# A change to a kernel

A Trainium2 kernel in raw Bass. Each change is traced through the code before it is run; then its result is given, and at the end why.

## The inputs

From the reference program:

~~~python
kernel_name = 'mk_adaln_d2_jaxref_r8_752cd1'
~~~

The reference program's inputs, by name, type and shape:

~~~text
L0_attn_x: float32 [4, 256, 256]
L0_attn_Wq: float32 [256, 2048]
L0_attn_Wk: float32 [256, 2048]
L0_attn_Wv: float32 [256, 2048]
L0_attn_Wz: float32 [256, 2048]
L0_attn_Wa: float32 [256, 16]
L0_attn_Wb: float32 [256, 16]
L0_attn_conv_q_w: float32 [2048, 4]
L0_attn_conv_k_w: float32 [2048, 4]
L0_attn_conv_v_w: float32 [2048, 4]
L0_attn_norm_w: float32 [2048]
L0_attn_Wout: float32 [2048, 256]
L0_ffn_lut: float32 [16]
L0_ffn_gate_idx: int32 [688, 256]
L0_ffn_up_idx: int32 [688, 256]
L0_ffn_down_idx: int32 [256, 688]
L0_c: float32 [4, 256]
L0_wmod: float32 [256, 1536]
L1_attn_wq_codes: float32 [256, 2048]
L1_attn_wq_scales: float32 [8, 2048]
L1_attn_bq: float32 [2048]
L1_attn_wk_codes: float32 [256, 2048]
L1_attn_wk_scales: float32 [8, 2048]
L1_attn_bk: float32 [2048]
L1_attn_wv_codes: float32 [256, 2048]
L1_attn_wv_scales: float32 [8, 2048]
L1_attn_bv: float32 [2048]
L1_attn_wo_codes: float32 [2048, 256]
L1_attn_wo_scales: float32 [64, 256]
L1_attn_bo: float32 [256]
L1_ffn_norm_w: float32 [256]
L1_ffn_gate_w: float32 [32, 256]
L1_ffn_w13: float32 [32, 256, 256]
L1_ffn_w2: float32 [32, 128, 256]
L1_ffn_shared_gate_w: float32 [256, 128]
L1_ffn_shared_up_w: float32 [256, 128]
L1_ffn_shared_down_w: float32 [128, 256]
L1_c: float32 [4, 256]
L1_wmod: float32 [256, 1536]
~~~

## The kernel

This version passes the check below. Parts that the changes do not touch are left out, as marked.

~~~python
from contextlib import ExitStack
import concourse.bass as bass
from concourse import mybir
ALU = mybir.AluOpType
ACT = mybir.ActivationFunctionType
AX = mybir.AxisListType
F32 = mybir.dt.float32
I32 = mybir.dt.int32
U32 = mybir.dt.uint32
P = 128
B, S, D = 4, 256, 256
T = B * S
KC = D // P
NT = T // P
H, HD, TAPS = 16, 128, 4
PAD = TAPS - 1
BAND = T + B * PAD
INTER, LUT = 688, 16
MT = -(-INTER // P)
# ... lines 20 to 25 stand in the diff
EW = 3 * D
# ... lines 27 to 33 stand in the diff
    ctx = ExitStack()
    named = {}
    def sg(name):
        if name not in named:
            named[name] = ctx.enter_context(nc.semaphore(name))
# ... lines 39 to 45 stand in the diff
        return ctx.enter_context(nc.sbuf_tensor(name, [P, cols], dt))[:, :]
    with ctx:
        psum = ctx.enter_context(nc.psum_tensor("psum", [P, 8 * 512], F32))[:, :]
        def bank(i, n=512):
            return psum[:, i * 512:i * 512 + n]
        x_t, h_t, G = sb("x_t", KC * T), sb("h_t", KC * T), sb("G", H * T)
        cst, par_in = sb("cst", C_ALL), sb("par_in", M_ALL)
        lut_w = sb("lut_w", LUTC)
        ident, ones, inv_d = cst[:, C_ID:C_ID + P], cst[:, C_ONE:C_ONE + P], cst[:, C_INV:C_INV + P]
# ... lines 55 to 66 stand in the diff
        stat, rstd, neg_half = few(NT), few(NT), few(2 * NT)
        ct = [few(KC * B), few(KC * B)]
# ... lines 69 to 78 stand in the diff
            for n in sizes:
                v.append(arena[:, o:o + n])
                o += n
# ... lines 82 to 97 stand in the diff
            T, T, T, T, T, T, 512, 512, 4 * 512, QKV, QKV, QKV, QKV, QKV, QKV, H * D, H * D)
        q_sb, k_sb, v_sb, prob, code, scl, w1 = [q0, q1], [k0, k1], [v0, v1], [p0, p1], [code0, code1], [scl0, scl1], [w10, w11]
        (xr, we0, we1, cb0, cb1, sg0, sg1, aa0, aa1, ov, code_t, oh, lg, ex, mk, eqs, pos, tot, m8, mi, mif) = carve(
# ... lines 101 to 107 stand in the diff
            return v.rearrange("p (b s) -> p b s", b=B)
        def by_tile(v, n=P):
            return v.rearrange("p (i t) -> p i t", t=n)
        def over_cols(v, n):
            return v.unsqueeze(2).broadcast_to([P, v.shape[1], n])
        def over_tiles(v, n):
            return v.unsqueeze(1).broadcast_to([P, n, v.shape[1]])
# ... lines 115 to 117 left out
        SA, CA, GA, SB_, CB, GB = range(6)
        block = ctx.enter_context(nc.Block())
        def mean_pe(pe, tag):
            for n in range(2):
                for k in range(KC):
# ... lines 123 to 135 stand in the diff
                i = nc.tensor.matmul(bank(4 + n), ones, ln_b[:, n * 512:n * 512 + 512], start=True, stop=True)
            i.then_inc(norm(tag, "spread")[0], 1)
        def square_act(act, tag, src, ready):
            act.wait_ge(*norm(*ready))
            nc.scalar.activation(ln_sq, src, ACT.Square).then_inc(norm(tag, "sq")[0], 1)
        def centre_dve(dve, tag):
            dve.wait_ge(*norm(tag, "mean"))
            for k in range(KC):
# ... lines 144 to 151 stand in the diff
                .then_inc(norm(tag, "diag")[0], 1)
        def rstd_pool(pool, tag):
            pool.wait_ge(*norm(tag, "stat"))
            nc.gpsimd.tensor_tensor(rstd, stat, neg_half[:, 0:NT], ALU.pow).then_inc(norm(tag, "rstd")[0], 1)
        def modulate_dve(dve, tag, l, w_shift, w_scale):
            dve.wait_ge(*norm(tag, "spread"))
            for k in range(KC):
                i = nc.vector.tensor_tensor(chunk(ln_c, k), chunk(ln_c, k), psum[:, 4 * 512:4 * 512 + T], ALU.mult)
            i.then_inc(norm(tag, "scaled")[0], 1)
            dve.wait_ge(*norm(tag, "scaled"))
            for k in range(KC):
                for b in range(B):
                    c = slice(k * T + b * S, k * T + b * S + S)
                    i = nc.vector.tensor_scalar(h_t[:, c], ln_c[:, c], modv(l, w_scale, k, b), modv(l, w_shift, k, b),
                                                ALU.mult, ALU.add)
            i.then_inc(norm(tag, "out")[0], 1)
        def layer_norm_dve(dve, tag, l, w_shift, w_scale):
            centre_dve(dve, tag)
            stat_dve(dve, tag, 1e-5)
            diag_dve(dve, tag)
            modulate_dve(dve, tag, l, w_shift, w_scale)
        def layer_norm_pe(pe, tag):
            mean_pe(pe, tag)
            var_pe(pe, tag)
            spread_pe(pe, tag)
# ... lines 177 to 185 left out
        def slot(i):
            return psum[:, i * T:i * T + T]
# ... lines 188 to 206 left out
        def since(h, n):
            return not isinstance(h, int) or h >= n
        def evens(h):
            return min(h + 1, H) if isinstance(h, int) else h + 1
        @block.sync
# ... lines 212 to 251 stand in the diff
                turn(2 * i, i, 0, True)
# ... lines 253 to 261 stand in the diff
                sp.dma_start(code[par], a["qkv_codes"][h]).then_inc(sg(f"a1_w{par}"), 16)
# ... lines 263 to 271 left out
            with sp.Fori(0, H // 2 - 1) as i:
                for par in range(2):
                    sp.wait_ge(sg("a1_wmul"), 2 * i + par + 1)
# ... lines 275 to 290 stand in the diff
            load_e(NE - 1, 0)
            for k in range(KC):
                sp.wait_ge(sg("y_out"), k + 1)
                sp.dma_start(out[:, k * T:(k + 1) * T], chunk(x_t, k)).then_inc(sg("out_written"), 16)
# ... lines 295 to 302 stand in the diff
                        i = nc.tensor.matmul(bank(6 + l)[:, f * B:f * B + B],
                                             wmod[l][:, k * 6 * D + f * P:k * 6 * D + f * P + P],
                                             ct[l][:, k * B:k * B + B], start=(k == 0), stop=(k == KC - 1))
# ... lines 306 to 312 stand in the diff
                for k in range(KC):
# ... lines 314 to 329 left out
            def turn(h, hh, par, st):
                def w(j, k):
                    return wh[par][:, (j * KC + k) * P:(j * KC + k) * P + P]
                if 1 in st:
                    pe.wait_ge(sg(f"a0_w{par}"), 16 * (hh + 1))
                    if since(h, 1):
                        pe.wait_ge(sg("a0_silu_v"), h)
# ... lines 337 to 342 stand in the diff
                    for i in range(NT):
                        t = nc.tensor.transpose(s_block(i), sz[par][:, i * P:i * P + P], ident)
                    t.then_inc(sg("a0_gT"), 1)
                if 1 in st:
# ... lines 347 to 359 stand in the diff
                    for i in range(NT):
# ... lines 361 to 378 left out
                if 1 in st:
# ... lines 380 to 389 stand in the diff
                    pe.wait_ge(sg("a0_v_tok"), h)
                    pe.wait_ge(sg("a0_silu_z"), evens(h))
# ... lines 392 to 399 left out
                    m.then_inc(sg("a0_o"), 1)
# ... lines 401 to 407 stand in the diff
                        for h in range(H):
# ... lines 409 to 412 left out
            spread_pe(pe, "r0")
# ... lines 414 to 420 stand in the diff
                for o in range(KC):
# ... lines 422 to 425 left out
            for m in range(MT):
# ... lines 427 to 429 left out
                project(slot(0), lambda k: lut_w[:, k * INTER + m * P:k * INTER + m * P + r], r).then_inc(sg("f_g"), 1)
# ... lines 431 to 523 left out
            nc.tensor.matmul(bank(2)[:, 0:NT * E], ones, mk, start=True, stop=True).then_inc(sg("moe_count"), 1)
            pe.wait_ge(sg("moe_oh"), 1)
            for t in range(NT):
                i = nc.tensor.matmul(bank(3)[0:1, 0:E], tok_id[:, t:t + 1], oh[:, t * E:t * E + E], start=(t == 0), stop=(t == NT - 1))
# ... lines 528 to 540 stand in the diff
                    for n in range(2):
                        for k in range(KC):
# ... lines 543 to 549 stand in the diff
                        i = nc.tensor.matmul(bank(4 + 2 * m + n), we[par][:, 2 * D + m * P:2 * D + m * P + P],
                                             aa[par][:, n * 512:n * 512 + 512], start=first, stop=last, skip_group_check=True)
# ... lines 552 to 566 stand in the diff
            for l in range(2):
                nc.scalar.activation(ct[l], ct[l], ACT.Silu).then_inc(sg("silu_c"), 1)
# ... lines 569 to 571 left out
            nc.scalar.activation(b_sb, psum[0:H, 2 * 512:2 * 512 + T], ACT.Copy).then_inc(sg("b_sb"), 1)
            def turn(h, hh, par, st):
                def cw(w, j):
                    return par_in[:, bass.ds(M_CW + (w * H + h) * TAPS + j, 1)]
                def silu_and_tap(w, s, dst):
# ... lines 577 to 584 left out
                            act.wait_ge(sg("a0_vT"), h - 1)
# ... lines 586 to 591 stand in the diff
                    if not since(h, 1):
# ... lines 593 to 595 left out
                if 3 in st:
                    act.wait_ge(sg("a0_gT"), h - 1)
                    nc.scalar.activation(G[:, bass.ds((h - 2) * T, T)], psum[:, 4 * 512:4 * 512 + T], ACT.Copy,
                                         scale=par_in[:, bass.ds(M_NW + h - 2, 1)]).then_inc(sg("a0_gT_sb"), 1)
                if 1 in st:
                    silu_and_tap(1, "k", ck)
                    silu_and_tap(2, "v", cv[par])
                    for s in "qk":
# ... lines 604 to 606 left out
                        nc.scalar.activation(sqr[s], c_[s], ACT.Square).then_inc(sg("a0_sq_" + s), 1)
# ... lines 608 to 610 left out
                    nc.scalar.activation(sz[par], slot(1), ACT.Silu).then_inc(sg("a0_silu_z"), 1)
                    act.wait_ge(sg("a0_ab"), h + 1)
                    nc.scalar.activation(gate, gate, ACT.Tanh, scale=0.5).then_inc(sg("a0_tanh"), 1)
                if 2 in st:
# ... lines 615 to 625 stand in the diff
            square_act(act, "n1", ln_c, ("n1", "centred"))
            for m in range(MT):
# ... lines 628 to 631 left out
                nc.scalar.activation(gsb[0:r, :], slot(0)[0:r, :], ACT.Silu).then_inc(sg("f_silu"), 1)
            square_act(act, "n2", ln_c, ("n2", "centred"))
            def turn1(h, hh, par, st):
                old = 1 - par
                def expo(b):
# ... lines 637 to 642 left out
                    for i in range(2):
                        e = nc.scalar.activation(prob[b % 2][:, i * S:i * S + S], bank(4 + b % 2)[:, i * S:i * S + S], ACT.Exp,
                                                 bias=nmax[:, 2 * b + i:2 * b + i + 1], scale=SCALE,
                                                 accum_out=rsum[:, 2 * b + i:2 * b + i + 1])
# ... lines 647 to 678 left out
            def expert(e, par):
# ... lines 680 to 682 left out
                nc.scalar.activation(sgl[par], slot(0), ACT.Silu).then_inc(sg("moe_silu"), 1)
# ... lines 684 to 687 left out
                expert(2 * i + 1, 1)
# ... lines 689 to 695 stand in the diff
                nc.vector.tensor_copy(mod[l], bank(6 + l)[:, 0:6 * n]).then_inc(done, 1)
# ... lines 697 to 713 left out
                i.then_inc(done, 1)
# ... lines 715 to 726 stand in the diff
                    for j in range(1, TAPS):
                        if j > 1:
                            dve.wait_ge(sg("a0_conv_" + s), 3 * h + j - 1)
                        nc.vector.scalar_tensor_tensor(by_batch(dst), by_batch(u[s])[:, :, j:j + S],
# ... lines 731 to 786 stand in the diff
                i = nc.vector.tensor_tensor(chunk(ln_c, k), slot(k), rb, ALU.mult)
# ... lines 788 to 927 left out
            dve.wait_ge(sg("moe_down"), NE)
            nc.vector.tensor_tensor(ln_c, psum[:, 4 * 512:8 * 512], h_t, ALU.add).then_inc(sg("y3"), 1)
            dve.wait_ge(sg("y3"), 1)
            residual_dve(dve, "y_out", 1, GB, ln_c)
# ... lines 932 to 943 stand in the diff
            def turn(h, hh, par, st):
                def blocks(t):
                    return by_tile(t[:, 0:T])
                def seams(t):
# ... lines 948 to 963 stand in the diff
                    pool.wait_ge(sg("a0_b"), 16 * (h + 1))
                    nc.gpsimd.tensor_tensor(seams(gate), by_batch(gate[:, 0:T])[:, :, P:P + PAD],
                                            over_cols(a_head.rearrange("p (b j) -> p b j", j=2)[:, :, 0], PAD),
                                            ALU.mult).then_inc(sg("a0_ab_seam"), 1)
                    pool.wait_ge(sg("a0_ab_seam"), h + 1)
                    nc.gpsimd.tensor_tensor(blocks(gate), blocks(gate), over_cols(a_head, P), ALU.mult).then_inc(sg("a0_ab"), 1)
                    for j, s in enumerate("qk"):
                        pool.wait_ge(sg("a0_conv_" + s), 3 * h + 3)
                        if since(h, 1):
# ... lines 973 to 1010 stand in the diff
            rstd_pool(pool, "n2")
            def weights(h, par, hh):
                pool.wait_ge(sg(f"a1_w{par}"), 80 * (hh + 1))
                if since(h, 2):
                    pool.wait_ge(sg("a1_v"), h - 1)
                nc.gpsimd.tensor_tensor(w1[par], code[par], scl[par], ALU.mult).then_inc(sg("a1_wmul"), 1)
# ... lines 1017 to 1028 left out
def kernel(**inputs):
# ... lines 1030 to 1033 left out
    def rows(w):
        return np.ascontiguousarray(w.reshape(-1, P, w.shape[1]).transpose(1, 0, 2)).reshape(P, -1)
    def heads(ws):
        return np.ascontiguousarray(np.stack([w.reshape(KC, P, H, HD) for w in ws]).transpose(3, 2, 0, 1, 4)).reshape(H, P, -1)
# ... lines 1038 to 1040 left out
    d_, s_ = np.arange(P), np.arange(S)
# ... lines 1042 to 1044 left out
    seam_lag = P + np.arange(PAD)[None, :] - d_[:, None]
    cst = np.concatenate([
# ... lines 1047 to 1053 stand in the diff
    down = np.zeros((MT * P, D), np.int32)
# ... lines 1055 to 1062 left out
    arrays = {
# ... lines 1064 to 1067 left out
        "par_in": np.concatenate(
            [x[f"L0_attn_conv_{j}_w"].reshape(H, P, TAPS).transpose(1, 0, 2).reshape(P, -1) for j in "qkv"]
            + [per_head(x["L0_attn_norm_w"]), rows(x["L0_attn_Wa"]), rows(x["L0_attn_Wb"])]
# ... lines 1071 to 1077 stand in the diff
        "qkv_scales": np.ascontiguousarray(qkv_scales.transpose(3, 2, 0, 1, 4)).reshape(H, 4, QKV),
# ... lines 1079 to 1092 left out
~~~

## The check

Each version is built for the chip and then run in the instruction-level simulator with its race detector on. The run must end, and the outputs must be finite and agree with the reference within bounds. A version can fail by a data race, a semaphore race, a deadlock, NaN or inf, wrong values, a read of memory that it has not written, or a refusal by the build. The simulator fills memory that was never written with NaN and refuses most reads of bytes that still belong to an earlier tile.

## Change 1, to the kernel above

~~~diff
--- before.py
+++ after.py
@@ -20,6 +20,8 @@
 UPC = KC * INTER
 LUTC = 2 * UPC + MT * D
 LW = LUTC // H
+LTURN = LUT // 2
+LPRE = 4 * LW
 E, TOPK, CAP = 32, 4, 256
 NE = E + 1
 QKV = 3 * KC * P
@@ -27,7 +29,8 @@
 SCALE = float(HD) ** -0.5
 assert LW * H == LUTC and HD == P
 C_ID, C_ONE, C_INV, C_STRICT, C_MASK, C_SEAM, C_COS, C_SIN, C_IOTA, C_TOK = 0, 128, 256, 384, 512, 640, 643, 899, 1155, 1187
-C_ALL = 1195
+C_SEL = 1195
+C_ALL = C_SEL + 4 * NT - 1
 M_CW, M_NW, M_WA, M_WB, M_BQKV, M_BO, M_RMS, M_GW = 0, 192, 208, 240, 272, 320, 322, 324
 M_ALL = 324 + KC * E
 def build(nc, a, out, b_rows, code_rows):
@@ -39,7 +42,7 @@
         return named[name]
     def norm(tag, step):
         order = [t for t in ("n0", "r0", "n1", "n2", "n3", "n4")
-                 if t not in {"mean": "r0 n4", "centred": "r0 n4", "scaled": "r0 n4", "out": "r0 n4", "sq": "r0", "var": "r0"}
+                 if t not in {"mean": "r0 n4", "centred": "r0 n4", "scaled": "r0 n4", "out": "r0 n4", "sq": "r0", "var": "r0", "rows": "r0", "rows_sb": "r0"}
                  .get(step, "").split()]
         return sg("norm_" + step), order.index(tag) + 1
     def sb(name, cols, dt=F32):
@@ -55,12 +58,12 @@
         strict, mask, seam = cst[:, C_STRICT:C_STRICT + P], cst[:, C_MASK:C_MASK + P], cst[:, C_SEAM:C_SEAM + PAD]
         cos_t, sin_t = cst[:, C_COS:C_COS + S], cst[:, C_SIN:C_SIN + S]
         iota_e, tok_id = cst[:, C_IOTA:C_IOTA + E], cst[:, C_TOK:C_TOK + NT]
-        small = sb("small", 560)
+        small = sb("small", 680)
         used = [0]
         def few(n):
             v = small[:, used[0]:used[0] + n]
             used[0] += n
-            assert used[0] <= 560
+            assert used[0] <= 640
             return v
         mod = [few(6 * KC * B), few(6 * KC * B)]
         msgn, mabs = few(6 * KC * B), few(6 * KC * B)
@@ -69,10 +72,11 @@
         a_tok, a_head = few(H * NT), few(NT)
         ssq_s, rqk0, rqk1 = few(2 * NT), few(2 * NT), few(2 * NT)
         rqk = [rqk0, rqk1]
+        ss_all = few(H * NT)
         nmax, rsum, rinv = few(8), few(8), few(8)
         lut = few(LUT)
         a_star = few(2)
-        ARENA = 26256
+        ARENA = 24576
         arena = sb("arena", ARENA)
         def carve(*sizes, base=0):
             o, v = base, []
@@ -82,16 +86,19 @@
             assert o <= ARENA, o
             return v
         UW = B * (S + PAD)
-        (uq, uk, uv, cq, ck, cv0, cv1, swq, swk, qr, kr, sqq, sqk, sz0, sz1, gate, gm, A, v_tok, on, sqon, ssacc,
-         wh0, wh1, lidx, lt0, lt1, lacc) = carve(
-            UW, UW, UW, T, T, T, T, T, T, T, T, T, T, T, T, BAND, BAND, BAND, T, T, T, T,
-            4 * KC * P, 4 * KC * P, LW, LW, LW, LW)
+        (uq, uk, uv, cq, ck, cv0, cv1, swq, swk, qr, kr, sqq, sqk, sz0, sz1, gate, gm, A, v_tok, junk,
+         wh0, wh1, lidx, lt_all, lacc, rows_sb) = carve(
+            UW, UW, UW, T, T, T, T, T, T, T, T, T, T, T, T, BAND, BAND, BAND, T, P,
+            4 * KC * P, 4 * KC * P, LW, LTURN * LW, LW, P)
         u, c_ = {"q": uq, "k": uk, "v": uv}, {"q": cq, "k": ck}
         sw, rot, sqr = {"q": swq, "k": swk}, {"q": qr, "k": kr}, {"q": sqq, "k": sqk}
-        cv, sz, wh, lt = [cv0, cv1], [sz0, sz1], [wh0, wh1], [lt0, lt1]
+        cv, sz, wh = [cv0, cv1], [sz0, sz1], [wh0, wh1]
+        lt = [lt_all[:, j * LW:j * LW + LW] for j in range(LTURN)]
         lidx_i = lidx.bitcast(I32)
         wmod = [G[:, 0:KC * 6 * D], G[:, KC * 6 * D:2 * KC * 6 * D]]
         b_sb = G[0:H, 2 * KC * 6 * D:2 * KC * 6 * D + T]
+        (pre_idx, pre_tmp) = carve(LPRE, LUT * LPRE, base=5 * T)
+        (post_idx, post_tmp) = carve(LPRE, LPRE, base=9 * T + H * D)
         ln_c, ln_sq, ln_b, wout, rb, gsb, hsb0, hsb1 = carve(KC * T, KC * T, T, H * D, T, T, T, T)
         hsb = [hsb0, hsb1]
         (q0, q1, k0, k1, v0, v1, p0, p1, pt_all, code0, code1, scl0, scl1, w10, w11, wo_c, wo_s) = carve(
@@ -101,7 +108,7 @@
             KC * T, EW, EW, T, T, T, T, T, T, T, T, NT * E, NT * E, NT * E, NT * E, NT * E, NT * E, NT * E,
             NT * 8, NT * 8, NT * 8, base=5 * T)
         we, code_b, sgl, aa = [we0, we1], [cb0, cb1], [sg0, sg1], [aa0, aa1]
-        t_star = small[0:1, 520:520 + NE].bitcast(I32)
+        t_star = small[0:1, 640:640 + NE].bitcast(I32)
         def chunk(t, k):
             return t[:, k * T:(k + 1) * T]
         def by_batch(v):
@@ -123,13 +130,18 @@
                     i = nc.tensor.matmul(bank(n), inv_d, x_t[:, k * T + n * 512:k * T + n * 512 + 512],
                                          start=(k == 0), stop=(k == KC - 1))
             i.then_inc(norm(tag, "mean")[0], 1)
+        def select(i):
+            return cst[:, C_SEL + 2 * NT - 1 - i:C_SEL + 4 * NT - 1 - i]
         def var_pe(pe, tag):
             pe.wait_ge(*norm(tag, "sq"))
             for t in range(NT):
                 for k in range(KC):
-                    i = nc.tensor.matmul(bank(2)[:, t:t + 1], ln_sq[:, k * T + t * P:k * T + t * P + P], inv_d[:, 0:1],
-                                         start=(k == 0), stop=(k == KC - 1))
-            i.then_inc(norm(tag, "var")[0], 1)
+                    i = nc.tensor.matmul(bank(2)[0:2 * NT, 0:P], select(t), ln_sq[:, k * T + t * P:k * T + t * P + P],
+                                         start=(t == 0 and k == 0), stop=(t == NT - 1 and k == KC - 1))
+            i.then_inc(norm(tag, "rows")[0], 1)
+            pe.wait_ge(*norm(tag, "rows_sb"))
+            nc.tensor.transpose(bank(3)[:, 0:2 * NT], ln_b[0:2 * NT, 0:P], ident[0:2 * NT, 0:2 * NT])\
+                .then_inc(norm(tag, "var")[0], 1)
         def spread_pe(pe, tag):
             pe.wait_ge(*norm(tag, "diag"))
             for n in range(2):
@@ -144,8 +156,10 @@
                 i = nc.vector.tensor_tensor(chunk(ln_c, k), chunk(x_t, k), psum[:, 0:T], ALU.subtract)
             i.then_inc(norm(tag, "centred")[0], 1)
         def stat_dve(dve, tag, eps):
+            dve.wait_ge(*norm(tag, "rows"))
+            nc.vector.tensor_copy(ln_b[0:2 * NT, 0:P], bank(2)[0:2 * NT, 0:P]).then_inc(norm(tag, "rows_sb")[0], 1)
             dve.wait_ge(*norm(tag, "var"))
-            nc.vector.tensor_scalar(stat, bank(2)[:, 0:NT], eps, None, ALU.add).then_inc(norm(tag, "stat")[0], 1)
+            nc.vector.tensor_scalar(stat, bank(3)[:, 0:NT], 1.0 / D, eps, ALU.mult, ALU.add).then_inc(norm(tag, "stat")[0], 1)
         def diag_dve(dve, tag):
             dve.wait_ge(*norm(tag, "rstd"))
             nc.vector.tensor_tensor(by_tile(ln_b), over_tiles(ident, NT), over_cols(rstd, P), ALU.mult)\
@@ -212,40 +226,42 @@
         def _(sp):
             sp.dma_start(ct[0], a["c0"]).then_inc(sg("in_c"), 16)
             sp.dma_start(ct[1], a["c1"]).then_inc(sg("in_c"), 16)
+            sp.dma_start(x_t, a["x"]).then_inc(sg("in_x"), 16)
             sp.dma_start(cst, a["cst"]).then_inc(sg("in_cst"), 16)
-            sp.dma_start(x_t, a["x"]).then_inc(sg("in_x"), 16)
             sp.dma_start(wmod[0], a["wmod0"]).then_inc(sg("in_wmod0"), 16)
             sp.dma_start(wmod[1], a["wmod1"]).then_inc(sg("in_wmod1"), 16)
             sp.dma_start(par_in, a["par_in"]).then_inc(sg("in_par"), 16)
             sp.dma_start(lut, a["lut"].broadcast_to([P, LUT])).then_inc(sg("in_lut"), 16)
+            sp.dma_start(pre_idx.bitcast(I32), a["idx_pre"]).then_inc(sg("idx_pre"), 16)
+            sp.wait_ge(*norm("n0", "out"))
+            sp.wait_ge(sg("lut_pre"), LUT - 1)
             sp.dma_start(lidx_i, a["idx"][0]).then_inc(sg("a0_idx"), 16)
-            sp.wait_ge(*norm("n0", "out"))
             for par in range(2):
                 sp.dma_start(wh[par], a["w_qkvz"][par]).then_inc(sg(f"a0_w{par}"), 16)
             sp.wait_ge(sg("b_sb"), 1)
             sp.dma_start(b_rows, b_sb).then_inc(sg("b_rows"), 16)
             sp.wait_ge(sg("b_rows"), 16)
-            def lut_out(h):
-                sp.wait_ge(sg("a0_lut_add"), LUT * (h + 1))
-                sp.dma_start(lut_w[:, bass.ds(h * LW, LW)], lacc).then_inc(sg("a0_lut_out"), 16)
+            def lut_out(h, hh):
+                sp.wait_ge(sg("a0_lut_add"), LTURN * (h + 1))
+                sp.dma_start(lut_w[:, bass.ds(LPRE + hh * LW, LW)], lacc).then_inc(sg("a0_lut_out"), 16)
             def turn(h, hh, par, ahead):
                 if since(h, 1):
-                    for s in "qk":
-                        sp.wait_ge(sg("a0_rope_" + s), 2 * h)
-                    sp.wait_ge(sg("a0_gm"), 4 * (h - 1) + 2)
+                    sp.wait_ge(sg("a0_gm"), h)
                 sp.dma_start(gate[:, 0:T], b_rows[bass.ds(h, 1), :].broadcast_to([P, T])).then_inc(sg("a0_b"), 16)
-                if since(h, 1):
-                    lut_out(h - 1)
                 for s in "qk":
+                    if since(h, 1):
+                        sp.wait_ge(sg("a0_rope_" + s), h)
                     sp.wait_ge(sg("a0_conv_" + s), 3 * h + 3)
                     sp.dma_start(sw[s][0:64, :], c_[s][64:128, :]).then_inc(sg("a0_sw_" + s), 16)
                     sp.dma_start(sw[s][64:128, :], c_[s][0:64, :]).then_inc(sg("a0_sw_" + s), 16)
                 if ahead:
                     sp.wait_ge(sg("a0_z"), h + 1)
                     sp.dma_start(wh[par], a["w_qkvz"][h + 2]).then_inc(sg(f"a0_w{par}"), 16)
-                if ahead or par == 0:
-                    sp.wait_ge(sg("a0_lut_tmp"), LUT * (h + 1))
-                    sp.dma_start(lidx_i, a["idx"][h + 1]).then_inc(sg("a0_idx"), 16)
+                if par == 1:
+                    lut_out(h, hh)
+                    if ahead:
+                        sp.wait_ge(sg("a0_lut_tmp"), LTURN * (h + 1))
+                        sp.dma_start(lidx_i, a["idx"][hh + 1]).then_inc(sg("a0_idx"), 16)
             turn(0, 0, 0, True)
             turn(1, 0, 1, True)
             with sp.Fori(1, H // 2 - 1) as i:
@@ -253,9 +269,8 @@
                 turn(2 * i + 1, i, 1, True)
             turn(H - 2, H // 2 - 1, 0, False)
             turn(H - 1, H // 2 - 1, 1, False)
-            lut_out(H - 1)
             sp.wait_ge(sg("a0_gT_sb"), H)
-            sp.wait_ge(sg("a0_on"), H)
+            sp.dma_start(post_idx.bitcast(I32), a["idx_post"]).then_inc(sg("idx_post"), 16)
             sp.dma_start(wout, a["w_out"]).then_inc(sg("in_wout"), 16)
             sp.wait_ge(*norm("n2", "out"))
             def load1(h, par):
@@ -275,16 +290,23 @@
                     load1(2 * i + par + 2, par)
             sp.wait_ge(sg("moe_codeT"), 1)
             sp.dma_start(code_rows, code_t[0:NE, :]).then_inc(sg("code_rows"), 16)
+            def load_up(e, par):
+                sp.dma_start(we[par][:, 0:2 * D], a["w_moe"][e][:, 0:2 * D]).then_inc(sg(f"moe_w13_{par}"), 16)
+            def load_down(e, par):
+                sp.dma_start(we[par][:, 2 * D:EW], a["w_moe"][e][:, 2 * D:EW]).then_inc(sg(f"moe_w2_{par}"), 16)
             for e in range(2):
-                sp.dma_start(we[e], a["w_moe"][e]).then_inc(sg(f"moe_w{e}"), 16)
+                load_up(e, e)
+                load_down(e, e)
             sp.wait_ge(sg("code_rows"), 16)
             for e in range(2):
                 sp.dma_start(code_b[e], code_rows[e:e + 1, :].broadcast_to([P, T])).then_inc(sg(f"moe_c{e}"), 16)
             def load_e(e, par):
+                sp.wait_ge(sg("moe_u"), e - 1)
+                load_up(e, par)
                 sp.wait_ge(sg("moe_act"), 2 * (e - 1))
                 sp.dma_start(code_b[par], code_rows[bass.ds(e, 1), :].broadcast_to([P, T])).then_inc(sg(f"moe_c{par}"), 16)
                 sp.wait_ge(sg("moe_down"), e - 1)
-                sp.dma_start(we[par], a["w_moe"][e]).then_inc(sg(f"moe_w{par}"), 16)
+                load_down(e, par)
             with sp.Fori(1, NE // 2) as i:
                 load_e(2 * i, 0)
                 load_e(2 * i + 1, 1)
@@ -295,8 +317,8 @@
             sp.wait_ge(sg("out_written"), 16 * KC)
         @block.tensor
         def _(pe):
-            pe.wait_ge(sg("silu_c"), 2)
-            for l in range(2):
+            def modulation(l):
+                pe.wait_ge(sg("silu_c"), 2)
                 pe.wait_ge(sg(f"in_wmod{l}"), 16)
                 for f in range(6 * KC):
                     for k in range(KC):
@@ -306,7 +328,11 @@
                 i.then_inc(sg("mod_ps"), 1)
             pe.wait_ge(sg("in_x"), 16)
             pe.wait_ge(sg("in_cst"), 16)
-            layer_norm_pe(pe, "n0")
+            mean_pe(pe, "n0")
+            modulation(0)
+            var_pe(pe, "n0")
+            modulation(1)
+            spread_pe(pe, "n0")
             pe.wait_ge(*norm("n0", "out"))
             pe.wait_ge(sg("in_par"), 16)
             for t in range(NT):
@@ -337,6 +363,12 @@
                     if since(h, 2):
                         pe.wait_ge(sg("a0_v_tok"), h - 1)
                     project(slot(0), lambda k: w(0, k), P).then_inc(sg("a0_q"), 1)
+                if 2 in st:
+                    pe.wait_ge(sg("a0_rows_sb"), h)
+                    if since(h, 2):
+                        pe.wait_ge(sg("a0_ssq_s"), h - 1)
+                    nc.tensor.transpose(bank(7)[:, P:2 * P], rows_sb, ident)\
+                        .then_inc(sg("a0_ssqT"), 1)
                 if 3 in st:
                     pe.wait_ge(sg("a0_g"), h - 1)
                     pe.wait_ge(sg("a0_A"), h - 1)
@@ -347,13 +379,14 @@
                     if since(h, 1):
                         pe.wait_ge(sg("a0_silu_z"), h)
                     if since(h, 2):
-                        pe.wait_ge(sg("a0_on"), h - 1)
+                        pe.wait_ge(sg("a0_g"), h - 1)
+                        pe.wait_ge(sg("a0_sqo"), h - 1)
                     project(slot(1), lambda k: w(1, k), P).then_inc(sg("a0_k"), 1)
                     pe.wait_ge(sg("a0_silu_q"), h + 1)
                     project(slot(0), lambda k: w(2, k), P).then_inc(sg("a0_v"), 1)
                 if 2 in st:
-                    pe.wait_ge(sg("a0_rope_q"), 2 * h)
-                    pe.wait_ge(sg("a0_rope_k"), 2 * h)
+                    pe.wait_ge(sg("a0_rope_q"), h)
+                    pe.wait_ge(sg("a0_rope_k"), h)
                     if since(h, 2):
                         pe.wait_ge(sg("a0_gT_sb"), h - 1)
                         pe.wait_ge(sg("a0_A"), h - 1)
@@ -380,10 +413,11 @@
                     for j, s in enumerate("qk"):
                         pe.wait_ge(sg("a0_sq_" + s), h + 1)
                         if since(h, 1) and j == 0:
-                            pe.wait_ge(sg("a0_ssq_s"), h)
+                            pe.wait_ge(sg("a0_rows_sb"), h)
                         for i in range(NT):
-                            m = nc.tensor.matmul(bank(7)[:, j * NT + i:j * NT + i + 1], sqr[s][:, i * P:i * P + P],
-                                                 ones[:, 0:1], start=True, stop=True)
+                            n = j * NT + i
+                            m = nc.tensor.matmul(bank(7)[0:2 * NT, 0:P], select(n), sqr[s][:, i * P:i * P + P],
+                                                 start=(n == 0), stop=(n == 2 * NT - 1))
                     m.then_inc(sg("a0_ssq"), 1)
                 if 2 in st:
                     pe.wait_ge(sg("a0_A"), h)
@@ -401,7 +435,7 @@
             turns0(pe, turn)
             pe.wait_ge(sg("in_wout"), 16)
             pe.wait_ge(sg("a0_gT_sb"), H)
-            pe.wait_ge(sg("a0_on"), H)
+            pe.wait_ge(sg("a0_sqo"), H)
             def out_project(w):
                 for m in range(KC):
                     for n in range(2):
@@ -414,7 +448,9 @@
             pe.wait_ge(sg("x1"), 1)
             layer_norm_pe(pe, "n1")
             pe.wait_ge(*norm("n1", "out"))
-            pe.wait_ge(sg("a0_lut_out"), 16 * H)
+            pe.wait_ge(sg("lut_pre"), LUT - 1)
+            pe.wait_ge(sg("a0_lut_out"), 16 * (H // 2))
+            pe.wait_ge(sg("lut_post"), 2 * LUT - 1)
             def down(m):
                 r = min(P, INTER - m * P)
                 pe.wait_ge(sg("f_h"), m + 1)
@@ -528,13 +564,13 @@
             i.then_inc(sg("moe_star_ps"), 1)
             pe.wait_ge(sg("moe_code"), 1)
             for t in range(NT):
-                i = nc.tensor.transpose(bank(4)[0:E, 0:P] if False else psum[0:E, 4 * 512 + t * P:4 * 512 + t * P + P],
+                i = nc.tensor.transpose(psum[0:E, 4 * 512 + t * P:4 * 512 + t * P + P],
                                         ex[:, t * E:t * E + E], ident)
             i.then_inc(sg("moe_codeT_ps"), 1)
             pe.wait_ge(sg("moe_codeT"), 1)
             pe.wait_ge(sg("moe_star"), 1)
             def up_e(e, par, hh):
-                pe.wait_ge(sg(f"moe_w{par}"), 16 * (hh + 1))
+                pe.wait_ge(sg(f"moe_w13_{par}"), 16 * (hh + 1))
                 for j, (ready, done) in enumerate((("moe_silu", "moe_g"), ("moe_gu", "moe_u"))):
                     if since(e, 1):
                         pe.wait_ge(sg(ready), e)
@@ -543,7 +579,8 @@
                             i = nc.tensor.matmul(slot(j)[:, n * 512:n * 512 + 512], we[par][:, k * D + j * P:k * D + j * P + P],
                                                  xr[:, k * T + n * 512:k * T + n * 512 + 512], start=(k == 0), stop=(k == KC - 1))
                     i.then_inc(sg(done), 1)
-            def down_e(e, par, first=False, last=False):
+            def down_e(e, par, hh, first=False, last=False):
+                pe.wait_ge(sg(f"moe_w2_{par}"), 16 * (hh + 1))
                 pe.wait_ge(sg("moe_act"), 2 * (e + 1))
                 for m in range(KC):
                     for n in range(2):
@@ -552,15 +589,15 @@
                 i.then_inc(sg("moe_down"), 1)
             up_e(0, 0, 0)
             up_e(1, 1, 0)
-            down_e(0, 0, first=True)
+            down_e(0, 0, 0, first=True)
             with pe.Fori(1, NE // 2) as i:
                 up_e(2 * i, 0, i)
-                down_e(2 * i - 1, 1)
+                down_e(2 * i - 1, 1, i - 1)
                 up_e(2 * i + 1, 1, i)
-                down_e(2 * i, 0)
+                down_e(2 * i, 0, i)
             up_e(NE - 1, 0, NE // 2)
-            down_e(NE - 2, 1)
-            down_e(NE - 1, 0, last=True)
+            down_e(NE - 2, 1, NE // 2 - 1)
+            down_e(NE - 1, 0, NE // 2, last=True)
         @block.scalar
         def _(act):
             act.wait_ge(sg("in_c"), 32)
@@ -586,6 +623,7 @@
                     elif since(h, 1):
                         act.wait_ge(sg("a0_sw_" + s), 32 * h)
                         act.wait_ge(sg("a0_rc_" + s), h)
+                        act.wait_ge(sg("a0_sq_" + s), h)
                     nc.scalar.activation(by_batch(dst), by_batch(u[s])[:, :, 0:S], ACT.Copy, scale=cw(w, 0))\
                         .then_inc(sg("a0_tap_" + s), 1)
                 if 1 in st:
@@ -615,11 +653,17 @@
                     act.wait_ge(sg("a0_vT"), h)
                     if since(h, 2):
                         act.wait_ge(sg("a0_o"), h - 1)
-                    nc.scalar.activation(v_tok, slot(0), ACT.Copy).then_inc(sg("a0_v_tok"), 1)
-                    act.wait_ge(sg("a0_on"), h)
-                    if since(h, 2):
-                        act.wait_ge(sg("a0_ss"), h - 1)
-                    nc.scalar.activation(sqon, on, ACT.Square).then_inc(sg("a0_sqon"), 1)
+                    act.wait_ge(sg("a0_rqk"), h)
+                    for i in range(NT):
+                        c = slice(i * P, i * P + P)
+                        m = nc.scalar.activation(v_tok[:, c], slot(0)[:, c], ACT.Copy,
+                                                 scale=rqk[1 - par][:, NT + i:NT + i + 1])
+                    m.then_inc(sg("a0_v_tok"), 1)
+                    act.wait_ge(sg("a0_o"), h)
+                    for i in range(NT):
+                        m = nc.scalar.activation(junk, slot(1)[:, i * P:i * P + P], ACT.Square, scale=rqk[1 - par][:, i:i + 1],
+                                                 accum_out=ss_all[:, bass.ds((h - 1) * NT + i, 1)])
+                    m.then_inc(sg("a0_sqo"), 1)
             turns0(act, turn)
             act.wait_ge(*norm("r0", "spread"))
             nc.scalar.activation(rb, psum[:, 4 * 512:4 * 512 + T], ACT.Copy).then_inc(sg("rms_sb"), 1)
@@ -689,7 +733,7 @@
             expert(NE - 1, 0)
         @block.vector
         def _(dve):
-            for l in range(2):
+            def modulation(l):
                 dve.wait_ge(sg("mod_ps"), l + 1)
                 n = KC * B
                 done = sg(f"mod{l}")
@@ -715,12 +759,21 @@
                 dve.wait_ge(done, 4)
             dve.wait_ge(sg("in_x"), 16)
             dve.wait_ge(sg("in_cst"), 16)
-            layer_norm_dve(dve, "n0", 0, SA, CA)
+            centre_dve(dve, "n0")
+            modulation(0)
+            stat_dve(dve, "n0", 1e-5)
+            diag_dve(dve, "n0")
+            dve.wait_ge(sg("in_lut"), 16)
+            dve.wait_ge(sg("idx_pre"), 16)
+            for j in range(LUT):
+                nc.vector.tensor_scalar(pre_tmp[:, j * LPRE:j * LPRE + LPRE], pre_idx.bitcast(I32), float(j), lut[:, j:j + 1],
+                                        ALU.is_equal, ALU.mult).then_inc(sg("pre_tmp"), 1)
+            modulate_dve(dve, "n0", 0, SA, CA)
+            modulation(1)
             dve.wait_ge(sg("ab_ps"), 1)
             nc.vector.tensor_copy(a_tok.rearrange("p (h i) -> p h i", i=NT),
                                   bank(0)[:, 0:NT * H].rearrange("p (i h) -> p h i", h=H)).then_inc(sg("a_sb"), 1)
             dve.wait_ge(sg("in_par"), 16)
-            dve.wait_ge(sg("in_lut"), 16)
             def turn(h, hh, par, st):
                 def conv(w, s, dst):
                     dve.wait_ge(sg("a0_tap_" + s), h + 1)
@@ -731,56 +784,76 @@
                                                        par_in[:, bass.ds(M_CW + (w * H + h) * TAPS + j, 1)],
                                                        by_batch(dst), ALU.mult, ALU.add).then_inc(sg("a0_conv_" + s), 1)
                 def rope(s):
-                    dve.wait_ge(sg("a0_sw_" + s), 32 * (h + 1))
-                    nc.vector.tensor_tensor(by_batch(sw[s]), by_batch(sw[s]), over_tiles(sin_t, B), ALU.mult)\
-                        .then_inc(sg("a0_rope_" + s), 1)
-                    dve.wait_ge(sg("a0_rope_" + s), 2 * h + 1)
-                    dve.wait_ge(sg("a0_rc_" + s), h + 1)
+                    dve.wait_ge(sg("a0_rs_" + s), h + 1)
                     nc.vector.tensor_tensor(rot[s], rot[s], sw[s], ALU.add).then_inc(sg("a0_rope_" + s), 1)
                 def look(js):
                     for j in js:
-                        if j == 0:
-                            dve.wait_ge(sg("a0_idx"), 16 * (h + 1))
-                        if since(h, 1) or j >= 2:
-                            dve.wait_ge(sg("a0_lut_add"), LUT * h + j - 1)
-                        nc.vector.tensor_scalar(lt[j % 2], lidx_i, float(j), lut[:, j:j + 1], ALU.is_equal, ALU.mult)\
+                        if j == 0 and par == 0:
+                            dve.wait_ge(sg("a0_idx"), 16 * (hh + 1))
+                        if j == 0 and since(h, 1):
+                            dve.wait_ge(sg("a0_lut_add"), LTURN * h)
+                        n = par * LTURN + j
+                        nc.vector.tensor_scalar(lt[j], lidx_i, float(n), lut[:, n:n + 1], ALU.is_equal, ALU.mult)\
                             .then_inc(sg("a0_lut_tmp"), 1)
+                def seams(t):
+                    return t[:, T:BAND].rearrange("p (b j) -> p b j", j=PAD)
+                if 2 in st:
+                    dve.wait_ge(sg("a0_tanh"), h)
+                    nc.vector.scalar_tensor_tensor(by_tile(gm[:, 0:T]), by_tile(gate[:, 0:T]), 1.0, over_tiles(mask, NT),
+                                                   ALU.add, ALU.mult)
+                    nc.vector.scalar_tensor_tensor(seams(gm), seams(gate), 1.0, over_tiles(seam, B), ALU.add, ALU.mult)\
+                        .then_inc(sg("a0_gm"), 1)
                 if 1 in st:
                     conv(0, "q", cq)
-                    look(range(0, 4))
+                    look(range(0, LTURN // 2))
+                if 2 in st:
+                    dve.wait_ge(sg("a0_ssqT"), h)
+                    if since(h, 2):
+                        dve.wait_ge(sg("a0_rqk"), h - 1)
+                    nc.vector.tensor_scalar(ssq_s, bank(7)[:, P:P + 2 * NT], 1e-24, None, ALU.max).then_inc(sg("a0_ssq_s"), 1)
+                if 1 in st:
                     conv(1, "k", ck)
                 if 2 in st:
                     dve.wait_ge(sg("a0_S"), h)
-                    dve.wait_ge(sg("a0_gm"), 4 * h)
+                    dve.wait_ge(sg("a0_gm"), h)
                     if since(h, 2):
                         dve.wait_ge(sg("a0_o"), h - 1)
                     nc.vector.tensor_tensor(A, psum[:, 4 * 512:4 * 512 + BAND], gm, ALU.mult).then_inc(sg("a0_A"), 1)
                 if 1 in st:
-                    look(range(4, 8))
                     conv(2, "v", cv[par])
                     rope("q")
-                    look(range(8, 12))
+                    look(range(LTURN // 2, LTURN))
                     rope("k")
                     dve.wait_ge(sg("a0_ssq"), h + 1)
                     if since(h, 1):
-                        dve.wait_ge(sg("a0_rqk"), h)
-                    nc.vector.tensor_scalar(ssq_s, bank(7)[:, 0:2 * NT], 1e-24, None, ALU.max).then_inc(sg("a0_ssq_s"), 1)
+                        dve.wait_ge(sg("a0_ssqT"), h)
+                    nc.vector.tensor_copy(rows_sb[0:2 * NT, :], bank(7)[0:2 * NT, 0:P]).then_inc(sg("a0_rows_sb"), 1)
                 if 2 in st:
                     dve.wait_ge(sg("a0_o"), h)
-                    dve.wait_ge(sg("a0_rqk"), h)
-                    if since(h, 2):
-                        dve.wait_ge(sg("a0_sqon"), h - 1)
-                        dve.wait_ge(sg("a0_g"), h - 1)
-                    nc.vector.tensor_tensor(by_tile(on), by_tile(slot(1)), over_cols(rqk[1 - par][:, 0:NT], P), ALU.mult)\
-                        .then_inc(sg("a0_on"), 1)
-                if 1 in st:
-                    look(range(12, 16))
+                    dve.wait_ge(sg("a0_silu_z"), h)
+                    for i in range(NT):
+                        c = slice(i * P, i * P + P)
+                        m = nc.vector.scalar_tensor_tensor(sz[1 - par][:, c], slot(1)[:, c], rqk[1 - par][:, i:i + 1],
+                                                           sz[1 - par][:, c], ALU.mult, ALU.mult)
+                    m.then_inc(sg("a0_g"), 1)
             turns0(dve, turn)
-            dve.wait_ge(sg("a0_ss"), H)
-            nc.vector.tensor_reduce(stat, by_tile(ssacc), AX.X, ALU.add).then_inc(sg("rms_sum"), 1)
+            dve.wait_ge(sg("a0_sqo"), H)
+            nc.vector.tensor_reduce(stat, ss_all.rearrange("p (h i) -> p i h", i=NT), AX.X, ALU.add).then_inc(sg("rms_sum"), 1)
             dve.wait_ge(sg("rms_sum"), 1)
             nc.vector.tensor_scalar(stat, stat, 1.0 / (H * HD), 1e-6, ALU.mult, ALU.add).then_inc(norm("r0", "stat")[0], 1)
             diag_dve(dve, "r0")
+            dve.wait_ge(sg("idx_post"), 16)
+            tail, n = lut_w[:, LUTC - LPRE:LUTC], 0
+            for j in range(LUT):
+                if n:
+                    dve.wait_ge(sg("lut_post"), n)
+                nc.vector.tensor_scalar(post_tmp if j else tail, post_idx.bitcast(I32), float(j), lut[:, j:j + 1],
+                                        ALU.is_equal, ALU.mult).then_inc(sg("lut_post"), 1)
+                n += 1
+                if j:
+                    dve.wait_ge(sg("lut_post"), n)
+                    nc.vector.tensor_tensor(tail, tail, post_tmp, ALU.add).then_inc(sg("lut_post"), 1)
+                    n += 1
             dve.wait_ge(sg("a0_out"), 1)
             dve.wait_ge(sg("rms_sb"), 1)
             for k in range(KC):
@@ -932,12 +1005,19 @@
         @block.gpsimd
         def _(pool):
             nc.gpsimd.memset(neg_half, -0.5).then_inc(sg("half"), 1)
-            nc.gpsimd.memset(small[0:1, 520:520 + NE].bitcast(I32), 0).then_inc(sg("star_zero"), 1)
+            nc.gpsimd.memset(small[0:1, 640:640 + NE].bitcast(I32), 0).then_inc(sg("star_zero"), 1)
             pool.wait_ge(sg("half"), 1)
             rstd_pool(pool, "n0")
+            for j in range(1, LUT):
+                pool.wait_ge(sg("pre_tmp"), j + 1)
+                if j > 1:
+                    pool.wait_ge(sg("lut_pre"), j - 1)
+                nc.gpsimd.tensor_tensor(lut_w[:, 0:LPRE], pre_tmp[:, 0:LPRE] if j == 1 else lut_w[:, 0:LPRE],
+                                        pre_tmp[:, j * LPRE:j * LPRE + LPRE], ALU.add).then_inc(sg("lut_pre"), 1)
             pool.wait_ge(*norm("n0", "out"))
             for s in "qkv":
-                i = nc.gpsimd.memset(by_batch(u[s])[:, :, 0:PAD], 0.0)
+                nc.gpsimd.memset(by_batch(u[s])[:, :, 0:PAD], 0.0)
+            i = nc.gpsimd.memset(rows_sb, 0.0)
             i.then_inc(sg("pads"), 1)
             pool.wait_ge(sg("a_sb"), 1)
             pool.wait_ge(sg("in_cst"), 16)
@@ -948,16 +1028,22 @@
                     return t[:, T:BAND].rearrange("p (b j) -> p b j", j=PAD)
                 def add(js):
                     for j in js:
-                        if j == 0:
+                        if j == 0 and par == 0:
                             continue
-                        pool.wait_ge(sg("a0_lut_tmp"), LUT * h + j + 1)
-                        if j == 1:
+                        pool.wait_ge(sg("a0_lut_tmp"), LTURN * h + j + 1)
+                        if j == 1 and par == 0:
                             if since(h, 1):
-                                pool.wait_ge(sg("a0_lut_out"), 16 * h)
+                                pool.wait_ge(sg("a0_lut_out"), 16 * hh)
                             nc.gpsimd.tensor_tensor(lacc, lt[0], lt[1], ALU.add).then_inc(sg("a0_lut_add"), 2)
                         else:
-                            pool.wait_ge(sg("a0_lut_add"), LUT * h + j)
-                            nc.gpsimd.tensor_tensor(lacc, lacc, lt[j % 2], ALU.add).then_inc(sg("a0_lut_add"), 1)
+                            pool.wait_ge(sg("a0_lut_add"), LTURN * h + j)
+                            nc.gpsimd.tensor_tensor(lacc, lacc, lt[j], ALU.add).then_inc(sg("a0_lut_add"), 1)
+                if 2 in st:
+                    pool.wait_ge(sg("a0_ssq_s"), h)
+                    if since(h, 2):
+                        pool.wait_ge(sg("a0_g"), h - 1)
+                        pool.wait_ge(sg("a0_sqo"), h - 1)
+                    nc.gpsimd.tensor_tensor(rqk[1 - par], ssq_s, neg_half, ALU.pow).then_inc(sg("a0_rqk"), 1)
                 if 1 in st:
                     nc.gpsimd.tensor_copy(a_head, a_tok[:, bass.ds(h * NT, NT)]).then_inc(sg("a0_a"), 1)
                     pool.wait_ge(sg("a0_a"), h + 1)
@@ -973,38 +1059,10 @@
                             pool.wait_ge(sg("a0_S"), h)
                         nc.gpsimd.tensor_tensor(by_batch(rot[s]), by_batch(c_[s]), over_tiles(cos_t, B), ALU.mult)\
                             .then_inc(sg("a0_rc_" + s), 1)
-                        add(range(4 * j, 4 * j + 4))
-                    pool.wait_ge(sg("a0_tanh"), h + 1)
-                    if since(h, 1):
-                        pool.wait_ge(sg("a0_A"), h)
-                    nc.gpsimd.tensor_tensor(blocks(gm), blocks(gate), over_tiles(mask, NT), ALU.mult).then_inc(sg("a0_gm"), 1)
-                    nc.gpsimd.tensor_tensor(seams(gm), seams(gate), over_tiles(seam, B), ALU.mult).then_inc(sg("a0_gm"), 1)
-                    pool.wait_ge(sg("a0_gm"), 4 * h + 2)
-                    nc.gpsimd.tensor_tensor(blocks(gm), blocks(gm), over_tiles(mask, NT), ALU.add)
-                    nc.gpsimd.tensor_tensor(seams(gm), seams(gm), over_tiles(seam, B), ALU.add).then_inc(sg("a0_gm_add"), 1)
-                    add(range(8, 12))
-                    pool.wait_ge(sg("a0_ssq_s"), h + 1)
-                    if since(h, 2):
-                        pool.wait_ge(sg("a0_on"), h - 1)
-                    nc.gpsimd.tensor_tensor(rqk[par], ssq_s, neg_half, ALU.pow).then_inc(sg("a0_rqk"), 1)
-                    pool.wait_ge(sg("a0_rqk"), h + 1)
-                    pool.wait_ge(sg("a0_gm_add"), h + 1)
-                    rk = rqk[par][:, NT:2 * NT]
-                    nc.gpsimd.tensor_tensor(blocks(gm), blocks(gm), over_cols(rk, P), ALU.mult).then_inc(sg("a0_gm"), 1)
-                    nc.gpsimd.tensor_tensor(seams(gm), seams(gm), over_cols(rk.rearrange("p (b j) -> p b j", j=2)[:, :, 0], PAD),
-                                            ALU.mult).then_inc(sg("a0_gm"), 1)
-                if 2 in st:
-                    pool.wait_ge(sg("a0_on"), h)
-                    pool.wait_ge(sg("a0_silu_z"), h)
-                    nc.gpsimd.tensor_tensor(sz[1 - par], sz[1 - par], on, ALU.mult).then_inc(sg("a0_g"), 1)
-                    pool.wait_ge(sg("a0_sqon"), h)
-                    if not since(h, 2):
-                        nc.gpsimd.tensor_copy(ssacc, sqon).then_inc(sg("a0_ss"), 1)
-                    else:
-                        pool.wait_ge(sg("a0_ss"), h - 1)
-                        nc.gpsimd.tensor_tensor(ssacc, ssacc, sqon, ALU.add).then_inc(sg("a0_ss"), 1)
-                if 1 in st:
-                    add(range(12, 16))
+                        pool.wait_ge(sg("a0_sw_" + s), 32 * (h + 1))
+                        nc.gpsimd.tensor_tensor(by_batch(sw[s]), by_batch(sw[s]), over_tiles(sin_t, B), ALU.mult)\
+                            .then_inc(sg("a0_rs_" + s), 1)
+                        add(range(j * LTURN // 2, (j + 1) * LTURN // 2))
             turns0(pool, turn)
             rstd_pool(pool, "r0")
             rstd_pool(pool, "n1")
@@ -1047,7 +1105,8 @@
         np.eye(P), np.ones((P, P)), np.full((P, P), 1.0 / D), lag > 0,
         ((lag >= 0) & (lag < TAPS)) * (0.5 * SCALE), (seam_lag < TAPS) * (0.5 * SCALE),
         np.cos(np.concatenate([ang, ang])), np.concatenate([-np.sin(ang), np.sin(ang)]),
-        np.tile(np.arange(E), (P, 1)), d_[:, None] + P * np.arange(NT)[None, :]], axis=1).astype(f)
+        np.tile(np.arange(E), (P, 1)), d_[:, None] + P * np.arange(NT)[None, :],
+        np.tile(np.arange(4 * NT - 1) == 2 * NT - 1, (P, 1))], axis=1).astype(f)
     idx = np.zeros((P, LUTC), np.int32)
     idx[:, 0:UPC] = rows(x["L0_ffn_gate_idx"].T)
     idx[:, UPC:2 * UPC] = rows(x["L0_ffn_up_idx"].T)
@@ -1071,7 +1130,8 @@
             + [per_head(x[f"L1_attn_b{j}"]) for j in "qkv"]
             + [x["L1_attn_bo"].reshape(KC, P).T, x["L1_ffn_norm_w"].reshape(KC, P).T, rows(x["L1_ffn_gate_w"].T)], axis=1),
         "lut": x["L0_ffn_lut"].reshape(1, LUT),
-        "idx": np.ascontiguousarray(idx.reshape(P, H, LW).transpose(1, 0, 2)),
+        "idx_pre": idx[:, 0:LPRE], "idx_post": idx[:, LUTC - LPRE:],
+        "idx": idx[:, LPRE:LUTC - LPRE].reshape(P, H // 2, LW).transpose(1, 0, 2),
         "w_qkvz": heads([x[f"L0_attn_W{j}"] for j in "qkvz"]),
         "w_out": rows(x["L0_attn_Wout"]),
         "qkv_codes": heads([x[f"L1_attn_w{j}_codes"] for j in "qkv"]),
~~~

### Trace

1. Hunks in order.
   - Constants: LTURN = 8, LPRE = 4·268 = 1072, and selector columns in `cst`.
   - `norm` gains the steps rows and rows_sb.
   - `small` grows to 680 and ARENA shrinks to 24576; the carves add junk, lt_all, rows_sb, pre_* and post_*.
   - The variance goes through `select(t)` into bank 2, then a transpose into bank 3.
   - SP: idx_pre/idx_post, one lut slice per pair of heads, split expert loads.
   - PE: modulation is interleaved with n0; ssq becomes rows in bank 7 plus a transpose into bank 7 columns 128 to 255.
   - ACT: `v_tok` is scaled by rqk; `a0_sqo` squares slot(1) directly.
   - DVE: pre and post lookups, gm, rows_sb, and `a0_g` straight from slot(1).
   - Pool: lut_pre, rqk moved, sin multiply; gm, g and ss removed.
   - Host: selector and index arrays.

2. Space. In columns: 2048 + 2048 + 16384 + 1226 + 388 + 4288 + 680 + 24576 = 51638, or 206552 bytes, below about 208 KiB. The turn carve ends at 24512, the pre carve at 5120 + 1072 + 17152 = 23344, and the post carve at 13312 + 2144 = 15456. The listed `few` calls total about 594, under 640, so `t_star` at 640..673 is clear of them. The spaces fit.

3. Does pre_tmp (6192..23344) meet the turn buffers early? SP waits `lut_pre` at LUT - 1 before it loads lidx and wh. Every projection needs wh, so cq, ck and the rest come later. The `rows_sb` memset lies at 24384, outside. Closed.

4. Variance rows. `select(i)` is columns 15-i..31-i of a strip whose only one is at 15, so row i receives the column sum; the other rows add zero. `start=(t == 0 and k == 0)` opens one group over [0:16, 0:128]. DVE copies 16 rows to ln_b, PE transposes them to bank 3, and stat multiplies by 1/D. diag overwrites ln_b only after rstd, which follows stat and the transpose. Counts: r0 is excluded from rows and rows_sb, and n4 has index 5 in both. Sound.

5. n0 interleaving, is there a cycle? PE: mean, modulation(0), var waiting for sq, then rows_sb. DVE: centre, modulation(0) on `mod_ps` 1, then the rows copy. PE then does modulation(1) and the spread; DVE diag waits only for Pool's rstd. No circular wait.

6. Lookup counts. Head 0: j=1 adds 2 and j=2..7 add 1 each, giving 8. Head 1: eight adds, giving 16, which is `LTURN * (h + 1)` at h=1. Pair 7 writes 1072 + 7·268 = 2948..3216, where the post tail begins. For h=15 the wait is 128. lidx for pair hh+1 loads after `a0_lut_tmp` reaches 8(h+1), and the overwrite of lacc waits `16 * hh`. The post loop gives 1 + 2·15 = 31. All agree.

7. Expert split. `load_up` for e=2 waits `moe_u` 1, the finish of expert 0's up; `load_down` waits `moe_down` 1. Up columns k·256 + j·128 stay below 512. Closed.

8. Normalisation algebra. v_tok block i is scaled by rqk column NT+i, the key token's factor, which gm formerly carried; the output is scaled by rqk column i. Pool's rqk overwrite waits `a0_g` and `a0_sqo` at h-1. The factors match.

9. Bank 7 in turn h. DVE reads `bank(7)[:, P:P + 2 * NT]` after `a0_ssqT` h, and PE later in turn h writes `bank(7)[0:2 * NT, 0:P]`. What holds that write until the read ends? The old wait on `a0_ssq_s` h became `a0_rows_sb` h, which DVE posted in turn h-1. The q half also waits `a0_sq_q` h+1. The printed conv q on DVE comes before the ssq_s read, so a Square that depends on conv q does not show the read finished. conv k follows the read, but only the k half waits `a0_sq_k`. On the printed lines the first eight matmuls are not ordered with the read. The columns differ, but the bank and quadrant 0 are shared. Lines 361 to 378 and 604 to 606 are not printed, so this one is possible rather than settled.

10. Slot(1), banks 2 and 3, after the o matmuls. ACT: `act.wait_ge(sg("a0_o"), h)` then eight `nc.scalar.activation(junk, slot(1)[...], ACT.Square, ...)`. DVE: `dve.wait_ge(sg("a0_o"), h)`, `dve.wait_ge(sg("a0_silu_z"), h)`, then eight `scalar_tensor_tensor` with `slot(1)[:, c]`. Is there an edge between them? ACT's wait for rqk concerns Pool; DVE does not wait on `a0_sqo`, and ACT does not wait on `a0_g` here. silu_z h was posted in the earlier turn. So at turn 1, with o = 1, both engines start from the same increment and read block 0 of bank 2 across all quadrants.

11. Was that pair formerly ordered? The removed lines had DVE alone read slot(1) into `on`, and ACT square `on` from SBUF after `a0_on`. The change removes that chain. The Trainium skill's PSUM page says two different engines in one bank and quadrant at once raise a collision, ScalarE read against VectorE read included, with wrong data for the readers. At h=8 and at the drain turn h=16 the pattern is the same; nothing alternates banks. The later PE waits on both `a0_g` and `a0_sqo` protect only the next overwrite. This stands open on every turn.

12. Remaining places. The gate reload waits `a0_gm` h after DVE's gm; A waits `a0_gm` h. sw reloads wait `a0_rope` h. The rope add waits rs, which follows rc on Pool with the same per-core partitions. ss_all columns (h-1)·8+i are written for heads 0..15 before the reduce waits `a0_sqo` H. The in-place sz product has both partition operands aligned at 0. wout covers 5120..9216, free after `a0_gT_sb` H. No further fault in these places.

13. Ranking. Values, counts and space hold, and no hang appears. The unordered ACT and DVE reads of banks 2 and 3 come first, at turn 1 on any schedule; the bank 7 pair is a second, possible one. The forecast is a PSUM bank conflict, tempered by whether the detector counts two reads as one.

Verdict before the run: it fails with a data race (chance of passing: 40 in 100).

### Result

The version failed with a data race.

~~~text
PsumBankConflict: PSUM bank conflict (core 0): PE WRITE(psum) and the earlier DVE READ(psum) both use PSUM bank 7, partitions 0-31, and nothing orders them: the earlier instruction is DVE instruction #84 and engine PE is only synchronized with DVE instructions through #79.
Prior Instruction I-2499 : DVE TensorScalarPtr wait:S[a0_ssqT]>=1 out=[dt.float32@small_set+376:[[680, 128], [1, 16]]] in=[dt.float32@psum_set+3712:[[4096, 128], [1, 16]], 0.000000000000000000000001] op0=AluOpType.max reverse0=False op1=AluOpType.bypass reverse1=False apply_transpose=False is_tensor_scalar_addr=False is_scalar_tensor_tensor=False is_tensor_tensor_scan=False negate_second_output=False  update:S[a0_ssq_s]++1
Current Instruction I-574 :  PE Matmult wait:S[a0_rows_sb]>=1 out=[dt.float32@psum_set+3584:[[4096, 16], [1, 128]]] in=[dt.float32@arena_set+11300:[[24576, 128], [1, 128]], dt.float32@cst_set+1210:[[1226, 128], [1, 16]]] start_tensor_calc=True stop_tensor_calc=False tile_size=(128, 32) tile_position=(0, 0) 
~~~

## Why change 1 failed

Another version passed the same check. Against the failing version (the hunks that bear on the fault; 2 others are left out):

~~~diff
--- before.py
+++ after.py
@@ -413,7 +413,7 @@
                     for j, s in enumerate("qk"):
                         pe.wait_ge(sg("a0_sq_" + s), h + 1)
                         if since(h, 1) and j == 0:
-                            pe.wait_ge(sg("a0_rows_sb"), h)
+                            pe.wait_ge(sg("a0_ssq_s"), h)
                         for i in range(NT):
                             n = j * NT + i
                             m = nc.tensor.matmul(bank(7)[0:2 * NT, 0:P], select(n), sqr[s][:, i * P:i * P + P],
@@ -660,8 +660,13 @@
                                                  scale=rqk[1 - par][:, NT + i:NT + i + 1])
                     m.then_inc(sg("a0_v_tok"), 1)
                     act.wait_ge(sg("a0_o"), h)
+                    if since(h, 2):
+                        act.wait_ge(sg("a0_sqo"), h - 1)
                     for i in range(NT):
-                        m = nc.scalar.activation(junk, slot(1)[:, i * P:i * P + P], ACT.Square, scale=rqk[1 - par][:, i:i + 1],
+                        if i == NT // 2:
+                            m.then_inc(sg("a0_sqo_lo"), 1)
+                            act.wait_ge(sg("a0_g_hi"), h)
+                        m = nc.scalar.activation(junk[:, i * P:i * P + P], slot(1)[:, i * P:i * P + P], ACT.Square, scale=rqk[1 - par][:, i:i + 1],
                                                  accum_out=ss_all[:, bass.ds((h - 1) * NT + i, 1)])
                     m.then_inc(sg("a0_sqo"), 1)
             turns0(act, turn)
@@ -831,7 +836,11 @@
                 if 2 in st:
                     dve.wait_ge(sg("a0_o"), h)
                     dve.wait_ge(sg("a0_silu_z"), h)
-                    for i in range(NT):
+                    for n in range(NT):
+                        i = (n + NT // 2) % NT
+                        if n == NT // 2:
+                            m.then_inc(sg("a0_g_hi"), 1)
+                            dve.wait_ge(sg("a0_sqo_lo"), h)
                         c = slice(i * P, i * P + P)
                         m = nc.vector.scalar_tensor_tensor(sz[1 - par][:, c], slot(1)[:, c], rqk[1 - par][:, i:i + 1],
                                                            sz[1 - par][:, c], ALU.mult, ALU.mult)
~~~

In a pair turn, PE transposes `rows_sb` into `bank(7)[:, P:2 * P]` and DVE reads `bank(7)[:, P:P + 2 * NT]` into `ssq_s`. PE then starts the next head's row sums in `bank(7)[0:2 * NT, 0:P]`. Before the change, that write waited `a0_ssq_s` h, posted by DVE's read of bank 7. The change makes it wait `a0_rows_sb` h, which DVE posted one turn earlier, before the transpose and before the read.

At h = 1, PE's other link, `a0_sq_q`, most likely reaches DVE only as far as conv q. The four `look(range(0, LTURN // 2))` instructions follow, then the read: 79 + 4 + 1 = 84, the message's numbers. The columns differ, but the bank and partitions 0-31 are shared. The rule comes from the message and from the PSUM page, which separates engines by bank and quadrant, not by address.

The repair, `pe.wait_ge(sg("a0_ssq_s"), h)`, is a cure: that increment belongs to the read. Nothing is lost, since the transpose already waited `a0_rows_sb` h.

A chip could be harmed: the PSUM page measured a TensorE write against a VectorE read raising a collision, disjoint columns included, and colliding reads mostly return wrong data.

The trace in hindsight. Step 9 holds the reported cause, but the verdict was led by another pair. Step 9's "possible rather than settled" is answered: the message finds no order between the read and the first matmul. It had rested partly on left-out lines.

Step 13 is false in "come first, at turn 1 on any schedule". On PE the printed row sums come before the `a0_A` wait that precedes the o matmuls, so bank 7 is met earlier.

Steps 10 and 11 are unsettled by this result: whether the checker objects to the ACT and DVE reads of slot(1) is not run. The passing version does not have that overlap: ACT takes blocks 0 to 3 (bank 2) while DVE takes 4 to 7 (bank 3), and `a0_sqo_lo` and `a0_g_hi` gate the swap. The space and count steps recount correctly.

To carry over. When a PSUM result gains a second stage in the same bank, check that the wait before the next write covers every other engine's last read of that bank and quadrant, not only an earlier one, even where the columns are disjoint.
